# A change to a kernel

A Trainium2 kernel in raw Bass. Each change is traced through the code before it is run; then its result is given, and at the end why.

## The inputs

From the reference program:

~~~python
kernel_name = 'mk_seq_preln_d2_jaxref_r8_9f075a'
~~~

The reference program's inputs, by name, type and shape:

~~~text
L0_attn_x: float32 [1, 1024, 512]
L0_attn_Wqkv: float32 [512, 384]
L0_attn_bqkv: float32 [384]
L0_attn_Wo: float32 [128, 512]
L0_attn_bo: float32 [512]
L0_ffn_w1: float32 [1792, 512]
L0_ffn_mean_w1: float32 [1792, 512]
L0_ffn_w2: float32 [512, 1792]
L0_ffn_mean_w2: float32 [512, 1792]
L0_ffn_w3: float32 [1792, 512]
L0_ffn_mean_w3: float32 [1792, 512]
L1_attn_q_a_w: float32 [512, 192]
L1_attn_q_a_norm_w: float32 [192]
L1_attn_q_b_w: float32 [192, 6144]
L1_attn_kv_a_w: float32 [512, 128]
L1_attn_kv_a_norm_w: float32 [64]
L1_attn_kv_b_w: float32 [64, 8192]
L1_attn_o_w: float32 [4096, 512]
L1_attn_idx_wq_w: float32 [512, 2048]
L1_attn_idx_wk_w: float32 [512, 128]
L1_attn_idx_weights_w: float32 [512, 16]
L1_ffn_lora_A: float32 [8, 16, 512]
L1_ffn_lora_B: float32 [8, 512, 16]
L1_ffn_W: float32 [512, 512]
L1_ffn_bias: float32 [512]
L1_ffn_lora_weights: float32 [8]
~~~

## The kernel

This version passes the check below. Parts that the changes do not touch are left out, as marked.

~~~python
from contextlib import ExitStack
import numpy as np
import concourse.bass as bass
from concourse import mybir
F32 = mybir.dt.float32
F32R = mybir.dt.float32r
BF16 = mybir.dt.bfloat16
I8 = mybir.dt.int8
ALU = mybir.AluOpType
ACT = mybir.ActivationFunctionType
AXX = mybir.AxisListType.X
P = 128
S = 1024
HID = 512
NT = S // P
NK = HID // P
D0 = 128
INTER = 1792
NI = INTER // P
HEADS, NOPE, ROPE, VD = 32, 128, 64, 128
QKD = NOPE + ROPE
QR, KR = 192, 64
IDXH, IDXD, TOPK = 16, 128, 128
PAIRS = HEADS // 2
LATW = QR + KR + ROPE + IDXH
LORA_N, LORA_R, LORA_SCALE = 8, 16, 2.0
EPS = 1e-5
BIG = 1.0e30
FUTURE = -3.0e38
# ... lines 30 to 39 stand in the diff
W2_FROM = NI // 2
TRI = [P * (t * (t + 1) // 2) for t in range(NT + 1)]
INDEX_TILES = ((1, 2, 3), (4, 5), (6, 7))
INDEX_COLS = ((P, 512), (512, 768), (768, 1024))
STEPS = 3 * IDXH
PAIR_AT = {24: 0, 28: 1, 32: 2, 34: 3, 37: 4, 39: 5, 42: 6, 44: 7}
LATER = len(PAIR_AT)
TAIL_ORDER = [(_step[0], int(_step[1:])) for _step in
              "P8 F0 F1 P9 F2 F3 P10 P11 M0 P12 L0 M1 P13 L1 M2 P14 L2 M3 P15 L3".split()]
TAIL_ACT = {8: "F0 F1", 9: "F2 F3", 11: "E0 E1", 12: "R0 E2", 13: "R1 E3", 14: "R2", 15: "R3"}
# ... lines 50 to 57 stand in the diff
    T20 T21 S2+ C0+ S3+ T22 T23 Q2+ C1+ T0+ Q3+ S4+ V3 T1+ S5+ S6+ C2+ S7+ T2+ T3+ C3+ Y0 T4+ Y1 T5+ Y2 S8+ T6+
    T7+ S9+ Y3"""
ACT_ORDER = """T10 T11 V0 T12 R0+ S11 S12 S13 T13 V1 T14 T15 S14 T16 T17 S15 T18 V2 T19 R1+ T20 T21 S0+ S1+ T22 W0 T23 S2+
    S3+ T0+ V3 T1+ R2+ W1 S4+ S5+ T2+ S6+ T3+ S7+ T4+ R3+ T5+ T6+ S8+ T7+ S9+ T8+ S10+ T9+"""
POOL_ORDER = """S8 S9 G0+ S10 S11 S12 R0+ G1+ S13 S14 S15 R1+ S0+ S1+ W0 S2+ G2+ S3+ W1 G3+ S4+ S5+ R2+ S6+ R3+ S7+"""
def steps(order, period):
    for step in order.split():
# ... lines 65 to 73 left out
NORM_ORDER = "T0 T1 T2 L0 T3 L1 L2 T4 T5 L3 T6 L4 T7 L5 L6 L7"
NORM_EVICT = "T0 T1 T2 L0 T3 L1 R T4 L2 T5 L3 T6 L4 T7 L5 L6 L7"
GROUPS = []
for _i in range(16):
    GROUPS.append([])
    for _c in range(1 if _i % NT < 4 else 2):
        GROUPS[_i].append((_c, sum(map(len, GROUPS))))
NG = sum(map(len, GROUPS))
GROUP = [(_i, _c, min(4, _i % NT + 1 - 4 * _c)) for _i in range(16) for _c, _g in GROUPS[_i]]
def build(nc, x_in, wqkv, bqkv, wo, bo, w1, m1, w2, m2, w3, m3, qa, qan, qb, kva, kvan, kvb, ow,
          iwq, iwk, iww, lA, lB, lW, lbias, lcoef, cos_q, sin_q, cos_k, sin_k, out,
          wq_d, wuvo_d, wfin_d):
    ctx = ExitStack()
    with ctx:
        def sem(name):
            return ctx.enter_context(nc.semaphore(name))
        def sbin(scope, name, shape, dt=F32):
            return scope.enter_context(nc.sbuf_tensor(name, shape, dt))
        def sb(name, shape, dt=F32):
            return sbin(ctx, name, shape, dt)
        x = sb("x", [P, NT * HID])
        xn_h = sb("xn_h", [P, NK, S], F32R)
        xn_l = sb("xn_l", [P, NK, S], F32R)
        ident = sb("ident", [P, P])
        ones = sb("ones", [P, P])
        stats = sb("stats", [P, NT * 6])
        mv = sb("mv", [P, NT, 2])
        rs_var = sb("rs_var", [P, 16])
        rs_sqrt = sb("rs_sqrt", [P, 16])
# ... lines 103 to 106 left out
        row_bc = sb("row_bc", [P, HID])
        n_scope = ExitStack()
        xn_t = sbin(n_scope, "xn_t", [P, 2, HID])
        n_scope.close()
        oT = sb("oT", [P, 2, HID], F32R)
        ps = ctx.enter_context(nc.psum_tensor("ps", [P, 8, 512], F32))
# ... lines 113 to 119 stand in the diff
        a_scope = ExitStack()
        qkT_h = sbin(a_scope, "qkT_h", [P, 2, S], F32R)
        qkT_l = sbin(a_scope, "qkT_l", [P, 2, S], F32R)
        v_h = sbin(a_scope, "v_h", [P, NT, D0], F32R)
        v_l = sbin(a_scope, "v_l", [P, NT, D0], F32R)
        bq_col = sbin(a_scope, "bq_col", [P, 2])
        bv_bc = sbin(a_scope, "bv_bc", [P, D0])
        wo_h = sbin(a_scope, "wo_h", [P, HID], F32R)
# ... lines 128 to 137 stand in the diff
        weff = sbin(f_scope, "weff", [P, 3, 512])
        wc = sbin(f_scope, "wc", [P, 2, 2, 2, 512], F32R)
        wc_h, wc_l = wc[:, :, 0], wc[:, :, 1]
        w2_h = sbin(f_scope, "w2_h", [P, 2, 512], F32R)
# ... lines 142 to 144 left out
        f_scope.close()
        xn1 = p0[:, 0:2, :].rearrange("p a s -> p (a s)").rearrange("p (t n) -> p t n", t=4)
        weff2 = (weff[:, 2, :], p0[:, 2, 0:512])
        w_scope.close()
        l_scope = ExitStack()
# ... lines 150 to 155 left out
        i_scope = ExitStack()
# ... lines 157 to 192 left out
        lW_sb = sbin(r_scope, "lW_sb", [P, NK, HID])
        wf0 = sbin(r_scope, "wf0", [P, HID])
        pr_even = sbin(r_scope, "pr_even", [P, 2, 512 + HID], F32R)
        pr_buf = (pr_even[:], pr_hl[:])
        wf = (wf0[:], lB_sb[:].rearrange("p k n -> p (k n)"))
        r_scope.close()
        i_scope.close()
        h_scope = ExitStack()
# ... lines 201 to 205 left out
        wuvo_h = sbin(h_scope, "wuvo_h", [P, 2, HID], F32R)
        wuvo_l = sbin(h_scope, "wuvo_l", [P, 2, HID], F32R)
# ... lines 208 to 216 left out
        wfin_h, wfin_l = (t[:].rearrange("p a s -> p (a s)").rearrange("p (k n) -> p k n", k=NK)
                          for t in (qc_h[0], qc_l[0]))
        h_scope.close()
# ... lines 220 to 232 stand in the diff
        ff_we, ff_tr, ff_hi, ff_lo = sems("ff_", "we tr hi lo")
        ff_we2, ff_tr2, ff_w2 = sems("ff_", "we2 tr2 w2")
        ff_gate, ff_up, ff_silu, ff_mul = sems("ff_", "gate up silu mul")
        fd_whi, fd_w, fd_hhi, fd_h, fd_mm, ff_y, ff_x = sems("fd_", "whi w hhi h mm y x")
        lt_ld, lt_w, lt_mm, lt_ev, lt_norm, lt_tr, lt_hi, lt_lo = sems("lt_", "ld w mm ev norm tr hi lo")
        lt_rot, lt_v = sems("lt_", "rot v")
        ik_ld, ik_w, ik_mm, ik_hi, ik_lo = sems("ik_", "ld w mm hi lo")
        ix_wh, ix_w, ix_q, ix_qhi, ix_qlo, ix_s, ix_r, ix_acc, ix_mask = sems("ix_", "wh w q qhi qlo s r acc mask")
        tk_max, tk_rep, tk_mask, tk_last = sems("tk_", "max rep mask last")
        pr_t, pr_tev, pr_mm, pr_out_w, pr_ev, pr_z, pr_sp = sems("pr_", "t tev mm out ev z sp")
        pr_ldq, pr_ldo = sems("pr_ldq", "0 1"), sems("pr_ldo", "0 1")
        pr_st = sems("pr_st", "0 1")
        pr_pe = sem("pr_pe")
        hd_ldq, hd_ldu = sems("hd_ldq", "0 1"), sems("hd_ldu", "0 1")
        hd_go, hd_wz, hd_q, hd_ev, hd_mc, hd_rc, hd_rot, hd_qhi, hd_qlo = sems("hd_", "go wz q ev mc rc rot qhi qlo")
        hd_s, hd_max, hd_exp, hd_rec, hd_p, hd_tr, hd_hi, hd_lo = sems("hd_", "s max exp rec p tr hi lo")
        hd_o, hd_ocp, hd_of, hd_ohi, hd_olo, hd_y, hd_x = sems("hd_", "o ocp of ohi olo y x")
        en_ld, en_tb, en_bt, en_mm, en_f, en_hi, en_lo, en_st = sems("en_", "ld tb bt mm f hi lo st")
        en_bias, en_y, en_o, en_c = sems("en_", "bias y o c")
        block = ctx.enter_context(nc.Block())
        def reach(e, signal, count):
            if count > 0:
                e.wait_ge(signal, count)
# ... lines 256 to 258 left out
        def f(ap):
            return ap.bitcast(F32)
        def mm3(pe, dst, lh, ll, rh, rl, start, stop):
            pe.matmul(dst, lh, rl, start=start, stop=False)
            pe.matmul(dst, ll, rh, start=False, stop=False)
            return pe.matmul(dst, lh, rh, start=False, stop=stop)
        def tile(t):
            return slice(t * P, (t + 1) * P)
        def xt(t):
            return x[:, t * HID:(t + 1) * HID]
        def two_banks(b, w=1024):
            return ps[:, b:b + 2, :].rearrange("p a n -> p (a n)")[:, 0:w]
        def index_tiles(step):
            phase, head = divmod(step, IDXH)
            tiles = INDEX_TILES[phase]
            first = IDXH * sum(map(len, INDEX_TILES[:phase])) + head * len(tiles)
# ... lines 275 to 288 left out
        def wt_chunk(chunk):
            m = min(chunk // NI, 2)
            return m, chunk - NI * m, 512 if m < 2 else 448
        def ring(chunk):
            slot, width = RING[chunk][0], wt_chunk(chunk)[2]
            return wring[:, slot, 0:width] if slot < 3 else row_bc[:, 0:width]
        def w2_chunk(g):
            return base[2][:].rearrange("p (c n) -> p c n", c=NK)[:, :, tile(g)]
        def norm_buf(l, t):
            return xn1[:, t % 4, :] if l == 1 else xn_t[:, t % 2, :]
        def norm_bank(l, t):
            return ps[:, t % 2 if l != 1 else t if t < 4 else 6 + t % 2, :]
        def h_chunk(g, half):
            return base[half][:, g * 512:(g + 1) * 512]
        def row(v, n, parts=P):
            return v.rearrange("(a n) -> a n", a=1).broadcast_to([parts, n])
# ... lines 305 to 318 stand in the diff
                rows, mrows = (a.rearrange("(c p) n -> p c n", p=P) for a in pairs[m])
                dst = base[m][:, s * width:(s + 1) * width]
                slot = ring(chunk)
                if m < 2:
                    ws, ms = rows[:, s, :], mrows[:, s, :]
                else:
# ... lines 325 to 336 stand in the diff
            for a, w, src in ((0, QR, qa), (QR, KR + ROPE, kva), (QR + KR + ROPE, IDXH, iww)):
                sp.dma_start(wlat_raw[:, :, a:a + w], src.rearrange("(k p) n -> p k n", p=P)).then_inc(lt_ld, 16)
            sp.wait_ge(ff_y, NT)
# ... lines 340 to 350 left out
            sp.dma_start(norm_bc[:, 0:QR], row(qan, QR)).then_inc(ld_l, 16)
            sp.dma_start(norm_bc[:, QR:QR + KR], row(kvan, KR)).then_inc(ld_l, 16)
            sp.dma_start(cosk[:], cos_k).then_inc(ld_l, 16)
            sp.dma_start(sink[:], sin_k).then_inc(ld_l, 16)
            sp.dma_start(cosq[:], cos_q).then_inc(ld_l, 16)
            sp.dma_start(sinq[:], sin_q).then_inc(ld_l, 16)
# ... lines 357 to 366 left out
            def load_final(part):
# ... lines 368 to 370 left out
                elif part < NK + LORA_N:
                    n = part - NK
                    sp.dma_start(lc_col[n * LORA_R:(n + 1) * LORA_R, :], row(lcoef[n:n + 1], 1, LORA_R)).then_inc(en_ld, 16)
# ... lines 374 to 386 left out
            def load_wq(pair):
                cols, slot = ds(pair * 256, 256), pair % 2
                for m, dst in enumerate((wq_h, wq_l)):
                    sp.dma_start(f(dst[:, slot, 0, :]), wq_d[m, 0:P, cols]).then_inc(hd_ldq[slot], 16)
                    sp.dma_start(f(dst[0:KR, slot, 1, :]), wq_d[m, P:QR, cols]).then_inc(hd_ldq[slot], 16)
                sp.dma_start(f(wq_h[KR:P, slot, 1, :]), wq_d[0, P:QR, cols]).then_inc(hd_ldq[slot], 16)
            def load_wuvo(pair):
                for m, dst in enumerate((wuvo_h, wuvo_l)):
                    sp.dma_start(f(dst[:, pair % 2, :]), wuvo_d[m, ds(pair * P, P), :]).then_inc(hd_ldu[pair % 2], 16)
# ... lines 396 to 437 left out
            for m, dst in enumerate((wfin_h, wfin_l)):
                sp.dma_start(f(dst).rearrange("p k n -> p (k n)"), wfin_d[m]).then_inc(ld_e, 16)
            sp.dma_start(row_bc[:], row(lbias, HID)).then_inc(ld_e, 16)
            meet(sp, 1)
            for t in range(NT):
                sp.wait_ge(en_o, t + 1)
                sp.dma_start(out[0, tile(t), :], xt(t)).then_inc(st_out, 16)
            sp.wait_ge(st_out, 16 * NT)
        @block.gpsimd
        def _(pool):
# ... lines 448 to 454 left out
            for chunk in range(WCHUNKS):
                m, s, width = wt_chunk(chunk)
                slot = ring(chunk)
                pool.wait_ge(ld_w[RING[chunk][0]], 32 * (RING[chunk][2] + 1))
                pool.tensor_tensor(slot, slot, base[m][:, s * width:(s + 1) * width], ALU.subtract).then_inc(wt_d, 1)
# ... lines 460 to 462 left out
            pool.tensor_tensor(wlat_l[:], wlat_raw[:], f(wlat_h[:]), ALU.subtract).then_inc(lt_w, 1)
# ... lines 464 to 466 left out
            pool.tensor_tensor(iwq_l[:, 1], iwq_raw[:, 2], f(iwq_h[:, 1]), ALU.subtract).then_inc(ik_w, 1)
# ... lines 468 to 471 left out
            def index_weights_lo(step):
                pool.wait_ge(ix_wh, step + 1)
                pool.tensor_tensor(iwq_l[:, step % 2], iwq_raw[:, step % 3], f(iwq_h[:, step % 2]),
                                   ALU.subtract).then_inc(ix_w, 1)
# ... lines 476 to 481 left out
            def index_lo(step):
                lo, hi = INDEX_COLS[step // IDXH]
                pool.wait_ge(ix_qhi, step + 1)
                pool.tensor_tensor(iqT_l[:, step % 2, 0:hi - lo], iq_f[:, step % 2, 0:hi - lo],
                                   f(iqT_h[:, step % 2, 0:hi - lo]), ALU.subtract).then_inc(ix_qlo, 1)
# ... lines 487 to 495 left out
            def lat_values():
# ... lines 497 to 502 left out
                pool.tensor_tensor(vt[:, :, 1], lv, f(vt[:, :, 0]), ALU.subtract).then_inc(lt_v, 1)
# ... lines 504 to 515 left out
            for step in range(STEPS):
# ... lines 517 to 522 left out
                if step == 1:
                    pool.wait_ge(lt_ev, NT)
                    pool.wait_ge(ld_l, 16 * 6)
# ... lines 526 to 546 left out
            def rotate_lo(p, i):
# ... lines 548 to 550 left out
                pool.tensor_tensor(qc_l[p % 2][:, h, c], rop[:, i % 2, 0, :], f(qc_h[p % 2][:, h, c]),
                                   ALU.subtract).then_inc(hd_qlo, 1)
            for kind, i in TAIL_ORDER:
                if kind == "P":
                    split_pair(i)
                elif kind == "F":
                    pool.wait_ge(en_hi, i + 1)
                    pool.tensor_tensor(wfin_l[:, i, :], wf[i % 2], f(wfin_h[:, i, :]), ALU.subtract).then_inc(en_lo, 1)
                elif kind == "M":
# ... lines 560 to 565 left out
                    pool.tensor_tensor(rop[:, i % 2, 0, :], rop[:, i % 2, 0, :], rop[:, i % 2, 1, :], ALU.subtract)\
# ... lines 567 to 569 left out
            def head_period(period):
                for kind, i, p in steps(POOL_ORDER, period):
                    if kind == "S":
                        w = (i % NT + 1) * P
                        pool.wait_ge(hd_rec, 8 * p + i // 2 + 1)
                        pool.tensor_scalar(pm[:, i % 4, 0:w], pm[:, i % 4, 0:w], smx[:, 32 + i:33 + i], 0.0,
                                           ALU.mult, ALU.add).then_inc(hd_p, 1)
# ... lines 577 to 580 left out
                    else:
                        c = slice(512 * i, 512 * i + 512)
                        pool.wait_ge(hd_ohi, 2 * p + i + 1)
                        pool.tensor_tensor(ol_l[:, p % 2, c], ol_f[:, i, :], f(ol_h[:, p % 2, c]), ALU.subtract)\
# ... lines 585 to 588 left out
            pool.wait_ge(ld_e, 48)
            for t in range(NT):
                pool.wait_ge(ln_xn, NT * 3 + t + 1)
                pool.tensor_tensor(xt(t), xt(t), row_bc[:], ALU.add).then_inc(en_bias, 1)
        @block.scalar
        def _(act):
# ... lines 595 to 601 stand in the diff
                act.activation(xn_h[:, :, tile(t)], norm_bank(l, t).rearrange("p (k s) -> p k s", k=NK),
                               COPY).then_inc(ln_hi, 1)
            chunks = list(range(WCHUNKS))
            def weight_chunk():
                chunk = chunks.pop(0)
                m, s, width = wt_chunk(chunk)
                slot = ring(chunk)
                act.wait_ge(wt_d, chunk + 1)
                act.activation(sgn[m][:, s * width:(s + 1) * width], slot, ACT.Sign)
# ... lines 611 to 629 stand in the diff
                act.activation(wc_h[:, g % 2, k, :], ps[:, 4 + k, :], COPY).then_inc(ff_hi, 1)
            def weight_down(g):
# ... lines 632 to 652 stand in the diff
                        sqrt(1, 4)
                        weight_hi(0, 0)
# ... lines 655 to 662 stand in the diff
            act.activation(table[:, 1:2], ones[:, 0:1], ACT.Silu)
            for t in range(4, NT):
                norm_hi(1, t)
            def gate_silu(g, half):
                act.wait_ge(ff_gate, 2 * g + half + 1)
                reach(act, ff_mul, 2 * (g - 1) + half + 1)
                act.activation(xn_t[:, half, :], ps[:, half, :], ACT.Silu).then_inc(ff_silu, 1)
            def down_hi(g):
                reach(act, fd_mm, g - 1)
                act.wait_ge(ff_w2, g + 1)
                act.activation(w2_h[:, g % 2, :].rearrange("p (c n) -> p c n", c=NK), w2_chunk(g), COPY)\
                    .then_inc(fd_whi, 1)
                for half in range(2):
                    act.wait_ge(ff_mul, 2 * g + half + 1)
                    act.activation(hT_h[:, g % 2, 512 * half:512 * half + 512], h_chunk(g, half), COPY)\
                        .then_inc(fd_hhi, 1)
            for g in range(NI):
                if g + 1 < NI:
# ... lines 681 to 683 left out
                if g + 1 < NI:
                    weight_hi(g + 1, 1)
                for _ in range(DOWN_CHUNKS.get(g, 0)):
                    weight_chunk()
# ... lines 688 to 695 left out
            def index_weights_hi(step):
# ... lines 697 to 700 left out
                act.activation(iwq_h[:, step % 2], iwq_raw[:, step % 3], COPY).then_inc(ix_wh, 1)
            for step in NORM_EVICT.split():
                t = int(step[1:] or 0)
                if step[0] == "T":
                    act.wait_ge(ln_tr, NT * 2 + t + 1)
                    act.activation(xn_h[:, :, tile(t)], ps[:, t % 2, :].rearrange("p (k s) -> p k s", k=NK),
                                   COPY).then_inc(ln_hi, 1)
                elif step[0] == "L":
                    act.wait_ge(lt_mm, t + 1)
                    act.activation(lat[:, t, :], ps[:, 2 + t % 4, 0:LATW], COPY).then_inc(lt_ev, 1)
# ... lines 711 to 713 left out
            for b in range(2):
                act.wait_ge(ik_mm, b + 1)
                act.activation(ikT_h[:, b * 512:(b + 1) * 512], ps[:, b, :], COPY).then_inc(ik_hi, 1)
            def lat_hi(t):
                act.wait_ge(lt_tr, t + 1)
                act.activation(latT_h[:, :, tile(t)], ps[:, 6 + t % 2, 0:3 * P].rearrange("p (k s) -> p k s", k=3),
                               COPY).then_inc(lt_hi, 1)
            def index_hi(step):
# ... lines 722 to 724 left out
                act.activation(iqT_h[:, step % 2, 0:hi - lo], ps[:, step % 2, 0:hi - lo], COPY).then_inc(ix_qhi, 1)
# ... lines 726 to 729 left out
            def pair_transposed(j):
# ... lines 731 to 733 left out
                act.activation(kvbT[:].rearrange("p a n -> p (a n)"), ps[:, bank, 0:4 * KR], COPY).then_inc(pr_tev, 1)
                act.wait_ge(pr_t, 2 * j + 2)
                act.activation(qbT[:].rearrange("p a n -> p (a n)"), ps[:, bank + 1, 0:2 * QR], COPY).then_inc(pr_tev, 1)
# ... lines 737 to 742 left out
            def pair_evict(j):
# ... lines 744 to 749 left out
                act.activation(pr_out[:, j % 2, 512:1024], ps[:, pair_bank(j) + 1, :], COPY).then_inc(pr_out_w, 1)
            def pair_hi(j):
                act.wait_ge(pr_out_w, j + 1)
                reach(act, pr_st[j % 2], 48 * (j // 2))
                act.activation(pr_buf[j % 2][:, 0, :], pr_out[:, j % 2, :], COPY).then_inc(pr_ev, 1)
# ... lines 755 to 775 left out
            def rotate_hi(p, i):
                h, n = divmod(i, 2)
                act.wait_ge(hd_rot, 4 * p + i + 1)
                act.activation(qc_h[p % 2][:, h, 512 * n:512 * n + 512], rop[:, i % 2, 0, :],
                               COPY).then_inc(hd_qhi, 1)
            def rotate_evict(i):
# ... lines 782 to 785 left out
                act.activation(rop[KR:P, i % 2, 1, :], ps[0:KR, i, :], COPY).then_inc(hd_ev, 1)
            def final_evict(k):
                act.wait_ge(en_mm, k + 1)
                reach(act, en_lo, k - 1)
                act.activation(wf[k % 2], ps[:, FINAL_BANKS[k], :], COPY).then_inc(en_f, 1)
                act.activation(wfin_h[:, k, :], ps[:, FINAL_BANKS[k], :], COPY).then_inc(en_hi, 1)
            act.wait_ge(en_ld, 16 * (2 + NK + LORA_N))
            act.activation(lc2_col[:], lc_col[:], COPY, scale=LORA_SCALE).then_inc(en_c, 1)
# ... lines 794 to 816 left out
            def head_period(period):
                for kind, i, p in steps(ACT_ORDER, period):
# ... lines 819 to 823 left out
                    elif kind == "T":
                        tq, c, nk = GROUP[i]
                        dst = pTa_h[:] if tq % NT < 4 else pTx_h
                        act.wait_ge(hd_tr, NG * p + i + 1)
                        act.activation(dst[:, 4 * c:4 * c + nk, tile(tq % 4)],
                                       ps[:, 4 + i % 2, 0:nk * P].rearrange("p (k s) -> p k s", k=nk),
                                       COPY).then_inc(hd_hi, 1)
                    elif kind == "V":
                        h, b = divmod(i, 2)
                        mine, other = slice(KR * h, KR * h + KR), slice(KR * (1 - h), KR * (1 - h) + KR)
                        act.wait_ge(hd_o, 4 * p + i + 1)
                        reach(act, hd_olo, 2 * (p - 1) + b + 1)
                        act.activation(ol_f[mine, b, :], ps[other, 6, :], COPY).then_inc(hd_ocp, 1)
                    elif kind == "W":
                        act.wait_ge(hd_of, 4 * p + i + 3)
                        reach(act, hd_y, 4 * p)
                        act.activation(ol_h[:, p % 2, 512 * i:512 * i + 512], ol_f[:, i, :], COPY).then_inc(hd_ohi, 1)
# ... lines 841 to 845 left out
            sqrt(6, NT)
            for t in range(NT):
                norm_hi(3, t)
        @block.vector
        def _(dve):
            def rsqrt(k, n, first=0):
# ... lines 852 to 860 stand in the diff
                dve.drain()
                dve.tensor_tensor(q, q, v, ALU.mult)
                dve.drain()
                dve.tensor_scalar(q, q, -0.5, 1.5, ALU.mult, ALU.add)
                dve.drain()
                dve.tensor_tensor(r, r, q, ALU.mult)
                dve.drain()
            def split(hi, lo, src):
                dve.tensor_copy(hi, src)
# ... lines 870 to 879 stand in the diff
                dve.tensor_scalar(rs_var[:, 0:NT], mv[:, :, 1], EPS, None, ALU.add)
                rsqrt(k, NT)
            def norm_lo(l, t):
                dve.wait_ge(ln_hi, NT * l + t + 1)
                dve.tensor_tensor(xn_l[:, :, tile(t)], norm_bank(l, t).rearrange("p (k s) -> p k s", k=NK),
                                  f(xn_h[:, :, tile(t)]), ALU.subtract).then_inc(ln_lo, 1)
            def norm_scale(l, t):
                if t >= (4 if l == 1 else 2):
                    dve.wait_ge(ln_tr, NT * l + t - (3 if l == 1 else 1))
                dve.tensor_scalar(norm_buf(l, t), xt(t), mv[:, t, 0:1], rs_out[:, t:t + 1],
                                  ALU.subtract, ALU.mult).then_inc(ln_xn, 1)
            def half_norm(k, first):
                dve.drain()
                for t in range(first, first + 4):
                    dve.bn_aggr(mv[:, t, :], stats[:, 6 * t:6 * t + 6])
# ... lines 895 to 931 stand in the diff
                dve.tensor_scalar(coef[:, m:m + 1], coef[:, m:m + 1], 1.0 / (INTER * HID), None, ALU.mult)
                dve.drain()
            def effective(s, k):
                dve.scalar_tensor_tensor(weff[:, k, :], sgn[k][:, ds(s * 512, 512)], coef[:, k:k + 1],
                                         base[k][:, ds(s * 512, 512)], ALU.mult, ALU.add).then_inc(ff_we, 1)
            def effective_down(s):
                reach(dve, ff_tr2, s - 1)
                sg, bs, dst = (a.rearrange("p (c n) -> p c n", c=NK) for a in (sgn[2][:], base[2][:], weff2[s % 2]))
                dve.scalar_tensor_tensor(dst, sg[:, :, ds(s * P, P)], coef[:, 2:3], bs[:, :, ds(s * P, P)],
                                         ALU.mult, ALU.add).then_inc(ff_we2, 1)
            def weight_lo(g, k):
                dve.wait_ge(ff_hi, 2 * g + k + 1)
                dve.tensor_tensor(wc_l[:, g % 2, k, :], ps[:, 4 + k, :], f(wc_h[:, g % 2, k, :]),
                                  ALU.subtract).then_inc(ff_lo, 1)
# ... lines 946 to 952 stand in the diff
                    effective(0, 0)
                    means(1, NI, 2 * NI)
                    effective(0, 1)
                    half_norm(1, 0)
                    for t in range(4):
                        norm_scale(1, t)
                    weight_lo(0, 0)
                    weight_lo(0, 1)
                if kind == "S":
# ... lines 962 to 964 left out
                    dve.tensor_scalar(sm0[:, NT + i:NT + i + 1], sm0[:, i:i + 1], -float(D0) ** -0.5, None, ALU.mult)\
                        .then_inc(at_max, 1)
                elif kind == "T":
                    for c in range(2):
                        dve.wait_ge(at_hi, 2 * i + c + 1)
                        dst = (slice(None), slice(4 * c, 4 * c + 4), tile(i % 4))
                        dve.tensor_tensor(pTx_l[dst], ps[:, 4 + c, :].rearrange("p (k s) -> p k s", k=4),
                                          f(pTx_h[dst]), ALU.subtract).then_inc(at_lo, 1)
                elif kind == "O":
                    dve.wait_ge(at_ohi, i + 1)
                    dve.tensor_tensor(oT[:, 1, :], ps[:, 6, :], f(oT[:, 0, :]), ALU.subtract).then_inc(at_ot, 1)
                    dve.reciprocal(sm0[:, 3 * NT + 4 * i:3 * NT + 4 * i + 4], sm0[:, 2 * NT + 4 * i:2 * NT + 4 * i + 4])
                    dve.drain()
                    if i == 1:
                        for t in range(4):
                            norm_lo(1, t)
                else:
                    dve.wait_ge(at_y, i + 1)
                    dve.scalar_tensor_tensor(xt(i), ps[:, 7 - i % 2, :], sm0[:, 3 * NT + i:3 * NT + i + 1], xt(i),
                                             ALU.mult, ALU.add).then_inc(at_x, 1)
# ... lines 985 to 996 left out
            def gate_mul(g, half):
                dve.wait_ge(ff_silu, 2 * g + half + 1)
                dve.wait_ge(ff_up, 2 * g + half + 1)
                dve.tensor_tensor(h_chunk(g, half), ps[:, 2 + half, :], xn_t[:, half, :], ALU.mult).then_inc(ff_mul, 1)
            def down_lo(g):
# ... lines 1002 to 1005 left out
                for half in range(2):
                    c = slice(512 * half, 512 * half + 512)
                    dve.wait_ge(fd_hhi, 2 * g + half + 1)
# ... lines 1009 to 1027 left out
            def down_add(i):
                dve.wait_ge(ff_y, i + 1)
                dve.tensor_tensor(xt(i), xt(i), ps[:, i, :], ALU.add).then_inc(ff_x, 1)
# ... lines 1031 to 1059 left out
            for b in range(2):
                c = slice(512 * b, 512 * b + 512)
                dve.wait_ge(ik_hi, b + 1)
                dve.tensor_tensor(ikT_l[:, c], ps[:, b, :], f(ikT_h[:, c]), ALU.subtract).then_inc(ik_lo, 1)
# ... lines 1064 to 1084 left out
            def lat_work(step):
# ... lines 1086 to 1089 left out
                elif step == 2:
                    lat_squares(QR, KR)
                    lat_means(1, KR)
                    dve.drain().then_inc(rs_v, 1)
                elif step == 4:
                    newton(5, 16)
                    dve.wait_ge(ld_l, 16 * 6)
# ... lines 1097 to 1102 left out
                elif LAT_AT <= step < LAT_AT + NT:
# ... lines 1104 to 1109 left out
                    dve.tensor_tensor(latT_h[KR:P, 1, tile(t)], src[KR:P, P:2 * P],
                                      f(latT_h[KR:P, 1, tile(t)]), ALU.subtract).then_inc(lt_lo, 1)
# ... lines 1112 to 1151 left out
            def output_add(i, bank, last):
                dve.tensor_tensor(xt(i), xt(i), ps[:, bank, :], ALU.add).then_inc(hd_x, 1)
# ... lines 1154 to 1156 left out
            def head_period(period):
                for kind, i, p in steps(DVE_ORDER, period):
# ... lines 1159 to 1172 left out
                    elif kind == "T":
# ... lines 1174 to 1177 left out
                        dve.tensor_tensor(dl[at], ps[:, 4 + i % 2, 0:nk * P].rearrange("p (k s) -> p k s", k=nk),
                                          f(dh[at]), ALU.subtract).then_inc(hd_lo, 1)
                    elif kind == "V":
# ... lines 1181 to 1183 left out
                        dve.tensor_tensor(ol_f[r, b, :], ps[r, 6, :], ol_f[r, b, :], ALU.add).then_inc(hd_of, 1)
# ... lines 1185 to 1196 left out
            norm_stats(3, 6)
            for t in range(NT + 2):
                if t < NT:
                    norm_scale(3, t)
                if 1 <= t <= NT:
                    norm_lo(3, t - 1)
                if t >= 2:
                    dve.wait_ge(en_bias, t - 1)
                    dve.wait_ge(en_y, t - 1)
                    dve.tensor_tensor(xt(t - 2), xt(t - 2), ps[:, 2 + (t + 1) % 2, :], ALU.add).then_inc(en_o, 1)
        @block.tensor
        def _(pe):
# ... lines 1209 to 1219 left out
            pe.wait_ge(at_w, 1)
            for u in range(4):
                m, n = divmod(u, 2)
                c = slice(512 * n, 512 * n + 512)
                for k in range(NK):
# ... lines 1225 to 1237 stand in the diff
                    pe.wait_ge(ff_lo, 2 * (g - 1) + k + 1)
                for c in range(NK):
                    last = pe.transpose(ps[:, 4 + k, tile(c)], weff[:, k, tile(c)], ident[:])
                last.then_inc(ff_tr, 1)
            def transposes_down(g):
                pe.wait_ge(ff_we2, g + 1)
                reach(pe, ff_w2, g - 1)
# ... lines 1245 to 1257 stand in the diff
                        last = mm3(pe, ps[:, 2 * (i % 2) + n, :], qkT_h[:, 0, tile(i)], qkT_l[:, 0, tile(i)],
                                   qkT_h[:, 1, c], qkT_l[:, 1, c], True, True)
                    last.then_inc(at_s, 1)
# ... lines 1261 to 1275 stand in the diff
                    for k in range(NT):
                        if i == 1 and k == 5:
                            transposes(0, 0)
                            transposes(0, 1)
                        last = mm3(pe, ps[:, 6, :], v_h[:, k, :], v_l[:, k, :], pTx_h[:, k, :], pTx_l[:, k, :],
                                   k == 0, k == NT - 1)
                    last.then_inc(at_o, 1)
                    if i == 1:
                        for t in range(4):
# ... lines 1285 to 1290 stand in the diff
                        True, True).then_inc(at_y, 1)
            def project(g, k, half, done):
                tokens = slice(512 * half, 512 * half + 512)
                pe.wait_ge(ff_lo, 2 * g + k + 1)
                if g == 0:
                    pe.wait_ge(ln_lo, NT + 4 * half + 4)
                if k == 0:
                    reach(pe, ff_silu, 2 * (g - 1) + half + 1)
                else:
                    reach(pe, ff_mul, 2 * (g - 1) + half + 1)
                for c in range(NK):
                    last = mm3(pe, ps[:, 2 * k + half, :], wc_h[:, g % 2, k, tile(c)], wc_l[:, g % 2, k, tile(c)],
                               xn_h[:, c, tokens], xn_l[:, c, tokens], c == 0, c == NK - 1)
# ... lines 1304 to 1312 left out
            for g in range(1, NI):
                for k, done in ((0, ff_gate), (1, ff_up)):
                    if g + 1 < NI:
# ... lines 1316 to 1330 left out
            for g in range(NI - 2):
                for i in DOWN_FIRST if g == 0 else range(NT):
                    if g == 0:
                        if i == 7:
                            pe.wait_ge(ff_w2, NI)
                        elif i < 4:
                            pe.wait_ge(ff_mul, 2 * (NI - 1) + i % 2 + 1)
                    last = down(g, i)
                last.then_inc(fd_mm, 1)
            for i in range(NT):
                down(NI - 2, i)
                down(NI - 1, i).then_inc(ff_y, 1)
# ... lines 1343 to 1383 left out
            def index_scores(step):
                par, first = step % 2, INDEX_COLS[step // IDXH][0]
# ... lines 1386 to 1485 left out
            def head_period(period):
                for kind, i, p in steps(PE_ORDER, period):
# ... lines 1488 to 1534 left out
                    elif kind == "Y":
                        half = 1 - p % 2
                        pe.wait_ge(hd_olo, 2 * p + half + 1)
# ... lines 1538 to 1556 left out
            for t in range(NT + 1):
                if t < NT:
                    norm_tile(3, t)
                if t:
                    if t == 1:
                        pe.wait_ge(ld_e, 48)
# ... lines 1563 to 1574 left out
def rope_tables():
# ... lines 1576 to 1579 left out
    ones, zero = np.ones((ROPE // 2, S), np.float32), np.zeros((ROPE // 2, S), np.float32)
# ... lines 1581 to 1584 left out
def kernel(**inputs):
# ... lines 1586 to 1589 left out
    for name, a in [(n, inputs[n]) for n in _INS] + list(rope_tables().items()):
        a = np.ascontiguousarray(a)
        arrays[f"in_{name}"] = a
        args.append(nc.dram_tensor(f"in_{name}", a.shape, F32, kind="ExternalInput").ap())
    args.append(nc.dram_tensor("out", (1, S, HID), F32, kind="ExternalOutput").ap())
    for name, shape in (("wq", (2, QR, PAIRS * 256)), ("wuvo", (2, PAIRS * P, HID)),
                        ("wfin", (2, P, NK * HID))):
        args.append(nc.dram_tensor(name, shape, F32).ap())
    build(nc, *args)
    return _run(nc, [arrays], core_ids=[0]).results[0]["out"]
~~~

## The check

Each version is built for the chip and then run in the instruction-level simulator with its race detector on. The run must end, and the outputs must be finite and agree with the reference within bounds. A version can fail by a data race, a semaphore race, a deadlock, NaN or inf, wrong values, a read of memory that it has not written, or a refusal by the build. The simulator fills memory that was never written with NaN and refuses most reads of bytes that still belong to an earlier tile.

## Change 1, to the kernel above

~~~diff
--- before.py
+++ after.py
@@ -30,10 +30,9 @@
 TAKEN = -3.3e38
 LIFT, SHRINK = 3.2e38, 1.0e-8
 WCHUNKS = 2 * NI + 16
-ROW_FREE = 9
 RING = []
 for _c in range(WCHUNKS):
-    _slot = _c % 3 if _c < ROW_FREE else (_c - ROW_FREE) % 4
+    _slot = _c % 4
     _users = [_n for _n in range(_c) if RING[_n][0] == _slot]
     RING.append((_slot, _users[-1] if _users else None, len(_users)))
 DOWN_CHUNKS = {0: 2, 1: 3, 2: 3, 3: 3, 4: 3, 5: 2}
@@ -50,8 +49,12 @@
 LAT_AT = 9
 def ds(start, size):
     return bass.ds(start, size)
-ATT_ORDER = [(_step[0], int(_step[1:])) for _step in
-             "S0 S1 S2 T0 S3 T1 S4 T2 S5 T3 S6 O0 T4 Y0 Y1 S7 Y2 T5 Y3 T6 T7 O1 Y4 Y5 Y6 Y7".split()]
+def items(order):
+    return [(step[0], int(step[1:])) for step in order.split()]
+ATT_PE = items("S0 S1 V0 V1 V2 V3 S2 V4 V5 V6 V7 T0 S3 T1 S4 T2 S5 T3 S6 O0 T4 S7 Y0 Y1 T5 Y2 T6 Y3 T7 O1 "
+               "Y4 Y5 Y6 Y7")
+ATT_ACT = items("S0 S1 C2 V0 C1 S2 C1 V1 T0 C1 T1 S3 T2 S4 C1 T3 S5 C1 S6 C1 O0 T4 C1 S7 T5 C1 T6 C1 T7 O1")
+ATT_DVE = items("S0 S1 W0 V0 S2 B0 V1 T0 S3 T1 S4 T2 S5 T3 S6 B4 O0 T4 S7 Y0 Y1 T5 Y2 T6 Y3 T7 O1 Y4 Y5 Y6 Y7")
 PE_ORDER = """T9 Q0+ S11 T10 V0 S12 T11 Q1+ T12 S13 T13 V1 T14 S14 T15 S15 T16 T17 V2 S0+ T18 T19 S1+ Q2+ T20 T21 S2+ S3+
     T22 T23 Q3+ S4+ T0+ V3 T1+ T2+ S5+ S6+ T3+ S7+ Y0 Y1 T4+ T5+ Y2 S8+ S9+ T6+ T7+ Y3 S10+ T8+"""
 DVE_ORDER = """C4 S10 T8 Q0+ T9 T10 S11 T11 V0 S12 T12 C5 S13 Q1+ C6 T13 V1 T14 S14 T15 S15 T16 T17 C7 S0+ T18 T19 S1+ V2
@@ -113,7 +116,14 @@
         pTx_h = xn_h[:].rearrange("p k s -> p (k s)").rearrange("p (b q) -> p b q", q=512)
         pTx_l = xn_l[:].rearrange("p k s -> p (k s)").rearrange("p (b q) -> p b q", q=512)
         w_scope = ExitStack()
-        base = [sbin(w_scope, f"base{m}", [P, NI * 512]) for m in range(3)]
+        base = [sbin(w_scope, f"base{m}", [P, NI * 512]) for m in range(2)]
+        q_scope = ExitStack()
+        attn_raw = sbin(q_scope, "attn_raw", [P, NK * 3 * D0 + HID])
+        bo_bc = sbin(q_scope, "bo_bc", [P, HID])
+        wqkv_h = sbin(q_scope, "wqkv_h", [P, NK, 3 * D0], F32R)
+        wqkv_l = sbin(q_scope, "wqkv_l", [P, NK, 3 * D0], F32R)
+        q_scope.close()
+        base.append(sbin(w_scope, "base2", [P, NI * 512]))
         sgn = [sbin(w_scope, f"sgn{m}", [P, NI * 512], I8) for m in range(3)]
         absum = sbin(w_scope, "absum", [P, WCHUNKS])
         coef = sbin(w_scope, "coef", [P, 3])
@@ -128,10 +138,6 @@
         wo_l = sbin(a_scope, "wo_l", [P, HID], F32R)
         sm0 = sbin(a_scope, "sm0", [P, 4 * NT])
         wring = sbin(a_scope, "wring", [P, 3, 512])
-        q_scope = ExitStack()
-        wqkv_h = sbin(q_scope, "wqkv_h", [P, NK, 3 * D0], F32R)
-        wqkv_l = sbin(q_scope, "wqkv_l", [P, NK, 3 * D0], F32R)
-        q_scope.close()
         p0 = sbin(a_scope, "p0", [P, 3, S])
         a_scope.close()
         f_scope = ExitStack()
@@ -220,13 +226,14 @@
         l_scope.close()
         def sems(prefix, names):
             return [sem(prefix + n) for n in names.split()]
-        ld_x, ld_a, ld_l, ld_e = sems("ld_", "x a l e")
+        ld_a, ld_l, ld_e = sems("ld_", "a l e")
+        ld_x = sems("ld_x", "0 1")
         ix_slot = sems("ix_", "ld0 ld1 ld2")
-        ld_w, row_free = sems("ld_w", "0 1 2 3"), sem("row_free")
+        ld_w = sems("ld_w", "0 1 2 3")
         consts, phase, st_out = sem("consts"), sem("phase"), sem("st_out")
         ln_xn, ln_tr, ln_hi, ln_lo = sems("ln_", "xn tr hi lo")
         rs_v, rs_s = sems("rs_", "v s")
-        at_w, at_proj, at_q, at_qkv, at_v = sems("at_", "w proj q qkv v")
+        at_rv, at_rs, at_w, at_proj, at_q, at_qkv, at_vhi, at_v, at_b = sems("at_", "rv rs w proj q qkv vhi v b")
         at_s, at_max, at_exp, at_tr, at_hi, at_lo = sems("at_", "s max exp tr hi lo")
         at_o, at_ohi, at_ot, at_y, at_x = sems("at_", "o ohi ot y x")
         wt_d, wt_abs, wt_tot = sems("wt_", "d abs tot")
@@ -305,14 +312,14 @@
         @block.sync
         def _(sp):
             for t in range(NT):
-                sp.dma_start(xt(t), x_in[0, tile(t), :]).then_inc(ld_x, 16)
-            sp.dma_start(base[2][:, 0:NK * 3 * D0].rearrange("p (k n) -> p k n", k=NK),
+                sp.dma_start(xt(t), x_in[0, tile(t), :]).then_inc(ld_x[t // 4], 16)
+            sp.dma_start(attn_raw[:, 0:NK * 3 * D0].rearrange("p (k n) -> p k n", k=NK),
                          wqkv.rearrange("(k p) n -> p k n", p=P)).then_inc(ld_a, 16)
-            sp.dma_start(base[2][:, 2048:2048 + HID], wo).then_inc(ld_a, 16)
             with nc.allow_non_contiguous_dma(reason="a small bias column"):
                 sp.dma_start(bq_col[:], bqkv[0:2 * D0].rearrange("(a p) -> p a", p=P)).then_inc(ld_a, 16)
             sp.dma_start(bv_bc[:], row(bqkv[2 * D0:3 * D0], D0)).then_inc(ld_a, 16)
-            sp.dma_start(row_bc[:], row(bo, HID)).then_inc(ld_a, 16)
+            sp.dma_start(attn_raw[:, NK * 3 * D0:], wo).then_inc(ld_a, 16)
+            sp.dma_start(bo_bc[:], row(bo, HID)).then_inc(ld_a, 16)
             pairs = ((w1, m1), (w3, m3), (w2, m2))
             for chunk in range(WCHUNKS):
                 m, s, width = wt_chunk(chunk)
@@ -325,12 +332,12 @@
                     c = slice((s % 4) * 448, (s % 4) * 448 + 448)
                     ws, ms = rows[:, s // 4, c], mrows[:, s // 4, c]
                 if chunk == 2 * NI:
-                    sp.wait_ge(at_w, 1)
+                    sp.wait_ge(at_w, 2)
+                    sp.wait_ge(at_proj, 6)
+                    sp.wait_ge(at_b, 2)
                 number, last, _ = RING[chunk]
                 if last is not None:
                     sp.wait_ge(wt_abs, last + 1)
-                elif number == 3:
-                    sp.wait_ge(row_free, 1)
                 sp.dma_start(dst, ms).then_inc(ld_w[number], 16)
                 sp.dma_start(slot, ws).then_inc(ld_w[number], 16)
             sp.wait_ge(ff_up, 2 * NI)
@@ -595,7 +602,7 @@
             COPY = ACT.Copy
             def sqrt(k, n, first=0):
                 c = slice(first, first + n)
-                act.wait_ge(rs_v, k + 1)
+                act.wait_ge(rs_v, k)
                 act.activation(rs_sqrt[:, c], rs_var[:, c], ACT.Sqrt).then_inc(rs_s, 1)
             def norm_hi(l, t):
                 act.wait_ge(ln_tr, NT * l + t + 1)
@@ -611,19 +618,25 @@
                 act.drain()
                 act.activation(slot, slot, ACT.Abs, accum_out=absum[:, chunk:chunk + 1])
                 act.drain().then_inc(wt_abs, 1)
-            sqrt(0, NT)
-            for t in range(NT):
-                norm_hi(0, t)
-                if t >= 1:
-                    weight_chunk()
+            for half in range(2):
+                act.wait_ge(at_rv, half + 1)
+                c = slice(4 * half, 4 * half + 4)
+                act.activation(rs_sqrt[:, c], rs_var[:, c], ACT.Sqrt).then_inc(at_rs, 1)
+                for t in range(4 * half, 4 * half + 4):
+                    norm_hi(0, t)
+                    if t >= 4:
+                        weight_chunk()
+            for _ in range(4):
+                weight_chunk()
             for u in range(4):
                 act.wait_ge(at_proj, u + 1)
                 if u >= 2:
                     act.wait_ge(at_qkv, u - 1)
                 act.activation(xn_t[:, u % 2, :], ps[:, u, :], ACT.Identity,
                                bias=bq_col[:, u // 2:u // 2 + 1]).then_inc(at_q, 1)
-                weight_chunk()
-            for _ in range(6):
+                if u < 2:
+                    weight_chunk()
+            for _ in range(3):
                 weight_chunk()
             def weight_hi(g, k):
                 act.wait_ge(ff_tr, 2 * g + k + 1)
@@ -632,21 +645,25 @@
                 act.wait_ge(ff_tr2, g + 1)
                 act.activation(w2_chunk(g), ps[:, 6 + g % 2, :].rearrange("p (c n) -> p c n", c=NK), COPY)\
                     .then_inc(ff_w2, 1)
-            for kind, i in ATT_ORDER:
+            for kind, i in ATT_ACT:
                 if kind == "S":
                     act.wait_ge(at_max, i + 1)
                     act.activation(p0[:, i % 3, :], two_banks(2 * (i % 2)), ACT.Exp,
                                    bias=sm0[:, NT + i:NT + i + 1], scale=float(D0) ** -0.5,
                                    accum_out=sm0[:, 2 * NT + i:2 * NT + i + 1])
                     act.drain().then_inc(at_exp, 1)
-                    weight_chunk()
+                elif kind == "C":
+                    for _ in range(i):
+                        weight_chunk()
+                elif kind == "V":
+                    act.wait_ge(at_proj, 5 + i)
+                    act.activation(v_h[:, 4 * i:4 * i + 4, :], ps[:, 6 + i, :].rearrange("p (k s) -> p k s", k=4), COPY)\
+                        .then_inc(at_vhi, 1)
                 elif kind == "T":
                     for c in range(2):
                         act.wait_ge(at_tr, 2 * i + c + 1)
                         act.activation(pTx_h[:, 4 * c:4 * c + 4, tile(i % 4)],
                                        ps[:, 4 + c, :].rearrange("p (k s) -> p k s", k=4), COPY).then_inc(at_hi, 1)
-                    if i in (4, 5):
-                        weight_chunk()
                 elif kind == "O":
                     if i == 1:
                         act.activation(table[:, 0:1], ones[:, 0:1], ACT.Sqrt)
@@ -655,8 +672,6 @@
                         weight_hi(0, 1)
                     act.wait_ge(at_o, i + 1)
                     act.activation(oT[:, 0, :], ps[:, 6, :], COPY).then_inc(at_ohi, 1)
-                    if i == 0:
-                        weight_chunk()
             for t in range(4):
                 norm_hi(1, t)
             sqrt(2, 4, 4)
@@ -852,9 +867,11 @@
                 dve.drain().then_inc(rs_v, 1)
                 newton(k, n, first)
             def newton(k, n, first=0):
+                dve.wait_ge(rs_s, k)
+                root(n, first)
+            def root(n, first):
                 c = slice(first, first + n)
                 v, r, q = rs_var[:, c], rs_out[:, c], rs_tmp[:, c]
-                dve.wait_ge(rs_s, k + 1)
                 dve.reciprocal(r, rs_sqrt[:, c])
                 dve.drain()
                 dve.tensor_tensor(q, r, r, ALU.mult)
@@ -870,10 +887,6 @@
                 dve.drain()
                 return dve.tensor_tensor(lo, src, f(hi), ALU.subtract)
             def norm_stats(l, k):
-                for t in range(NT if l == 0 else 0):
-                    dve.wait_ge(ld_x, 16 * NT)
-                    dve.bn_stats(stats[:, 6 * t:6 * t + 6], xt(t))
-                dve.drain()
                 for t in range(NT):
                     dve.bn_aggr(mv[:, t, :], stats[:, 6 * t:6 * t + 6])
                 dve.drain()
@@ -895,37 +908,44 @@
                 dve.drain()
                 dve.tensor_scalar(rs_var[:, first:first + 4], mv[:, first:first + 4, 1], EPS, None, ALU.add)
                 rsqrt(k, 4, first)
-            def norm(l, k):
-                norm_stats(l, k)
-                for t in range(NT):
-                    norm_scale(l, t)
-                    if t >= 1:
-                        norm_lo(l, t - 1)
-                norm_lo(l, NT - 1)
+            raw = attn_raw[:, 0:NK * 3 * D0].rearrange("p (k n) -> p k n", k=NK)
+            def first_norm(half):
+                c = slice(4 * half, 4 * half + 4)
+                dve.wait_ge(ld_x[half], 64)
+                for t in range(4 * half, 4 * half + 4):
+                    dve.bn_stats(stats[:, 6 * t:6 * t + 6], xt(t))
                 dve.drain()
-            norm(0, 0)
-            dve.wait_ge(ld_a, 80)
-            raw = base[2][:, 0:NK * 3 * D0].rearrange("p (k n) -> p k n", k=NK)
-            split(wqkv_h[:], wqkv_l[:], raw)
-            split(wo_h[:], wo_l[:], base[2][:, 2048:2048 + HID])
+                for t in range(4 * half, 4 * half + 4):
+                    dve.bn_aggr(mv[:, t, :], stats[:, 6 * t:6 * t + 6])
+                dve.drain()
+                dve.tensor_scalar(rs_var[:, c], mv[:, c, 1], EPS, None, ALU.add)
+                dve.drain().then_inc(at_rv, 1)
+                dve.wait_ge(at_rs, half + 1)
+                root(4, 4 * half)
+            first_norm(0)
+            for t in range(4):
+                norm_scale(0, t)
+                if t >= 1:
+                    norm_lo(0, t - 1)
+            first_norm(1)
+            for t in range(4, NT):
+                norm_scale(0, t)
+                norm_lo(0, t - 1)
+                if t == 4:
+                    dve.wait_ge(ld_a, 80)
+                split(wqkv_h[:, t - 4, :], wqkv_l[:, t - 4, :], raw[:, t - 4, :])
+            norm_lo(0, NT - 1)
             dve.drain().then_inc(at_w, 1)
-            for t in range(NT):
-                dve.tensor_tensor(xt(t), xt(t), row_bc[:], ALU.add)
-            dve.drain().then_inc(row_free, 1)
             for u in range(4):
                 m, n = divmod(u, 2)
                 c = slice(512 * n, 512 * n + 512)
                 dve.wait_ge(at_q, u + 1)
                 split(qkT_h[:, m, c], qkT_l[:, m, c], xn_t[:, u % 2, :])
                 dve.drain().then_inc(at_qkv, 1)
-            for b in range(2):
-                dve.wait_ge(at_proj, 5 + b)
-                tmp = xn_t[:, b, :].rearrange("p (k s) -> p k s", k=4)
-                for i in range(4):
-                    dve.tensor_tensor(tmp[:, i, :], ps[:, 4 + b, tile(i)], bv_bc[:], ALU.add)
-                dve.drain()
-                split(v_h[:, 4 * b:4 * b + 4, :], v_l[:, 4 * b:4 * b + 4, :], tmp)
-                dve.drain().then_inc(at_v, 1)
+            def values(b):
+                dve.wait_ge(at_vhi, b + 1)
+                dve.tensor_tensor(v_l[:, 4 * b:4 * b + 4, :], ps[:, 6 + b, :].rearrange("p (k s) -> p k s", k=4),
+                                  f(v_h[:, 4 * b:4 * b + 4, :]), ALU.subtract).then_inc(at_v, 1)
             def means(m, a, b):
                 dve.tensor_reduce(coef[:, m:m + 1], ps[:, 7, a:b], AXX, ALU.add)
                 dve.drain()
@@ -946,7 +966,19 @@
             def row_stats(i):
                 dve.wait_ge(at_x, i + 1)
                 dve.bn_stats(stats[:, 6 * i:6 * i + 6], xt(i))
-            for kind, i in ATT_ORDER:
+            for kind, i in ATT_DVE:
+                if kind == "V":
+                    values(i)
+                    continue
+                if kind == "W":
+                    split(wo_h[:], wo_l[:], attn_raw[:, NK * 3 * D0:])
+                    dve.drain().then_inc(at_w, 1)
+                    continue
+                if kind == "B":
+                    for t in range(i, i + 4):
+                        dve.tensor_tensor(xt(t), xt(t), bo_bc[:], ALU.add)
+                    dve.drain().then_inc(at_b, 1)
+                    continue
                 if kind == "O" and i == 1:
                     dve.wait_ge(wt_tot, 1)
                     means(0, 0, NI)
@@ -1225,13 +1257,14 @@
                     last = mm3(pe, ps[:, u, :], wqkv_h[:, k, tile(m)], wqkv_l[:, k, tile(m)],
                                xn_h[:, k, c], xn_l[:, k, c], k == 0, k == NK - 1)
                 last.then_inc(at_proj, 1)
-            for t in range(NT):
+            def value_tile(t):
+                dst = ps[:, 6 + t // 4, tile(t % 4)]
+                pe.matmul(dst, ones[0:1, :], bv_bc[0:1, :], start=True, stop=False)
                 for k in range(NK):
-                    last = mm3(pe, ps[:, 4 + t // 4, tile(t % 4)], xn_h[:, k, tile(t)], xn_l[:, k, tile(t)],
-                               wqkv_h[:, k, tile(2)], wqkv_l[:, k, tile(2)], k == 0, k == NK - 1)
+                    last = mm3(pe, dst, xn_h[:, k, tile(t)], xn_l[:, k, tile(t)],
+                               wqkv_h[:, k, tile(2)], wqkv_l[:, k, tile(2)], False, k == NK - 1)
                 if t % 4 == 3:
                     last.then_inc(at_proj, 1)
-            pe.wait_ge(at_qkv, 4)
             def transposes(g, k):
                 pe.wait_ge(ff_we, 2 * g + k + 1)
                 if g:
@@ -1245,13 +1278,18 @@
                 for c in range(NK):
                     last = pe.transpose(ps[:, 6 + g % 2, tile(c)], weff2[g % 2][:, tile(c)], ident[:])
                 last.then_inc(ff_tr2, 1)
-            for kind, i in ATT_ORDER:
+            for kind, i in ATT_PE:
+                if kind == "V":
+                    value_tile(i)
+                    continue
                 if kind == "T" and i == 7:
                     pe.wait_ge(wt_abs, 2 * NI)
                     pe.wait_ge(at_x, 3)
                     pe.matmul(ps[:, 7, 0:2 * NI], ones[:], absum[:, 0:2 * NI], start=True, stop=True).then_inc(wt_tot, 1)
                 if kind == "S":
-                    if i >= 2:
+                    if i == 0:
+                        pe.wait_ge(at_qkv, 4)
+                    elif i >= 2:
                         pe.wait_ge(at_exp, i - 1)
                     for n in range(2):
                         c = slice(512 * n, 512 * n + 512)
@@ -1261,15 +1299,13 @@
                 elif kind == "T":
                     pe.wait_ge(at_exp, i + 1)
                     for c in range(2):
-                        if i == 0:
-                            pe.wait_ge(at_v, c + 1)
-                        else:
-                            pe.wait_ge(at_lo, 2 * i + c - 1)
+                        reach(pe, at_lo, 2 * i + c - 1 if i else 0)
                         for k in range(4):
                             last = pe.transpose(ps[:, 4 + c, tile(k)], p0[:, i % 3, tile(4 * c + k)], ident[:])
                         last.then_inc(at_tr, 1)
                 elif kind == "O":
                     pe.wait_ge(at_lo, 8 * (i + 1))
+                    pe.wait_ge(at_v, 2)
                     if i:
                         pe.wait_ge(at_ot, i)
                         pe.wait_ge(at_x, 4)
@@ -1285,6 +1321,8 @@
                             norm_tile(1, t)
                 else:
                     pe.wait_ge(at_ot, i // 4 + 1)
+                    if i == 0:
+                        pe.wait_ge(at_w, 2)
                     if i >= 2:
                         pe.wait_ge(at_x, i - 1)
                     mm3(pe, ps[:, 7 - i % 2, :], oT[:, 0, tile(i % 4)], oT[:, 1, tile(i % 4)], wo_h[:], wo_l[:],
~~~

### Trace

1. The hunks, in order.
 - `_slot = _c % 4`: `row_bc` (slot 3) joins the ring from chunk 3, and `ROW_FREE` goes.
 - `ATT_ORDER` becomes `ATT_PE`, `ATT_ACT` and `ATT_DVE`, with new kinds V, W, B and C.
 - `base[2]` is allocated later, over a closed scope of `attn_raw`, `bo_bc`, `wqkv_h`, `wqkv_l`; the old `q_scope` beside `p0` goes.
 - Semaphores: `ld_x` becomes two; `row_free` goes; `at_rv`, `at_rs`, `at_vhi`, `at_b` come.
 - SP: loads go to the new buffers, and chunk 28 waits on three signals.
 - ACT: `sqrt` waits one less; the first norm runs in halves; the `weight_chunk()` calls are moved; V evicts banks 6 and 7.
 - DVE: `root`, `first_norm`, `values`, W and B; `newton` waits one less.
 - PE: `value_tile` seeds the bias by a one-row matmul; V, S0, T, O and Y0 get changed waits.

2. Ring. Chunks 0 to 3 take slots 0 to 3 with `last` None; chunk 4 has last 0, chunk 27 last 23, chunk 43 last 39. Does slot 3 collide with the old bias? The bias now goes to `bo_bc`, so `row_bc` has no other early use in the printed lines. The Pool engine's wait `32 * (RING[chunk][2] + 1)` follows the same table. The `row_free` wait and its increment left together.

3. Scope overlay. `attn_raw` is 4·384+512 = 2048 words, `bo_bc` 512, `wqkv_h` and `wqkv_l` 1536 each: 5632 words, against 7168 for `base2`. The overlay fits and the later offsets do not move. Can a chunk-28 DMA overwrite a live operand? `sp.wait_ge(at_w, 2)` covers both splits of `attn_raw`, `at_proj` 6 covers PE's last use of `wqkv_*`, and `at_b` 2 covers both reads of `bo_bc`. Each signal is on the finishing instruction or on a drain. That closes the overlay.

4. Loads. `ld_a` collects wqkv, bq, bv, wo and bo: five times 16 is 80, matching `dve.wait_ge(ld_a, 80)` at t = 4. PE reads `bv_bc` only after `at_w` 1, which follows that wait. `ld_x[half]` gets four times 16 = 64, and DVE waits for the full 64, as the Trainium skill's DMA page requires when several DMAs share a semaphore.

5. First norm. DVE raises `at_rv` to 1, ACT takes the root and raises `at_rs` to 1, DVE goes on. DVE does scale 0 to 3 with lo 0 to 2, then raises `at_rv` to 2; ACT has finished hi 0 to 3 by then or does so without DVE's help. For t = 4, `norm_scale` waits `ln_tr` 3. No cycle appears in the printed lines. `rs_v` now has one increment fewer, and `sqrt` waits `k` while `newton` waits `rs_s` at `k`: sqrt(1,4) waits for 1, which is the first remaining increment. The numbering agrees.

6. Values. Bank 6 takes tiles 0 to 3, bank 7 tiles 4 to 7. Each `value_tile` opens with `start=True`. Does that clear spoil a neighbour? The clear removes bits and not data over the bank, by the Trainium skill's PSUM page; tile 0's group is finished before tile 1 opens, so its sums stay. The one-row matmul gives 1·bv on each token partition, and the rest accumulates. ACT reads bank 6 after `at_proj` 5, DVE after `at_vhi` 1; PE's next write there is O0, after `at_v` 2. Y0 uses bank 7 later still. No bank conflict here.

7. Aliasing. `pTx_h` lies over `xn_h`. ACT's T0 writes it after `at_tr`, and PE issues T0 after V7, while matmuls complete in order, so the value reads are over. The dropped `at_v` wait at T0 protected banks 4 and 5, which values no longer use. `oT` overlays `xn_t`, but `values` no longer uses `xn_t`.

8. Weight chunks on ACT. `weight_chunk` pops one chunk and raises `wt_abs` by one. PE holds this line before T7:
 `pe.wait_ge(wt_abs, 2 * NI)`, with NI = 14, so 28.
 Does ACT supply 28 before it needs PE's T7? Old count: 7 in the norm loop, 4 in the u loop, 6 after it, 8 at S, 2 at T4 and T5, 1 at O0: 28, exactly enough.
 New count: the half loop calls it only for t = 4 to 7, 4; `for _ in range(4)`, 8; u = 0 and 1, 10; `for _ in range(3)`, 13.
 `ATT_ACT` then holds C2 (15), and single C1 items after V0 (16), S2 (17), T0 (18), S4 (19), S5 (20), S6 (21), T4 (22), T5 (23) and T6 (24).
 The kinds S, T and O no longer call `weight_chunk()`. The total is 24.

9. Can another increment raise `wt_abs` to 28? The only printed increment is `act.drain().then_inc(wt_abs, 1)` inside `weight_chunk`. The old attention phase needed none from elsewhere, since its calls sum to 28 on their own, and `DOWN_CHUNKS` sums to 16, making 44 = `WCHUNKS`. The edited ACT part is printed in full up to O1. The next calls stand in the `for g in range(NI)` loop, after the attention items on the same in-order ACT queue.

10. Follow the stop. ACT completes the C1 after T6 with `wt_abs` at 24, then meets T7 and waits `at_tr` 15. PE's T7 transposes, which raise it, stand behind the wait for 28. ACT cannot pass T7 to reach further chunks. DVE's T7 waits `at_hi` 15, from ACT. The cycle is ACT on PE on ACT. SP and Pool only load and subtract ahead; neither raises `wt_abs`.

11. Other places before that. PE's S0 takes `at_qkv` 4, and ACT's u loop is fed by the projections ahead of it. DVE's W0 raises `at_w` to 2 long before Y0 asks for it. B0 and B4 precede the matching Y adds, with a drain between. The semaphores come to about 145, against the 256 on the core, of which some are reserved. No earlier fault shows.

12. Weighing. The overlay and the value banks are closed by printed waits, and the halved norm shows no cycle in the printed lines. The chunk count is short by four on every schedule, with PE waiting for 28 and ACT able to give 24 before it needs PE. The forecast is a hang at T7 of the attention phase, with no output to compare.

Verdict before the run: it deadlocks (chance of passing: 3 in 100).

### Result

The version deadlocked.

~~~text
DeadlockException: Deadlock detected!
simulate(): machine quiescent with 32 timeline(s) still parked — deadlock:
  core 0 I-149: parked on SemWait { wait: SyncWait { sync_type: semaphore, id: 142, ant_name: Some("wt_abs"), wait_mode: sem_ge_imm, wait_value: Some(25), wait_reg: None }, receive_overhead_ns: 0 }
  core 0 I-2138: parked on SemWait { wait: SyncWait { sync_type: semaphore, id: 133, ant_name: Some("at_tr"), wait_mode: sem_ge_imm, wait_value: Some(15), wait_reg: None }, receive_overhead_ns: 8 }
  core 0 I-5278: parked on SemWait { wait: SyncWait { sync_type: semaphore, id: 134, ant_name: Some("at_hi"), wait_mode: sem_ge_imm, wait_value: Some(15), wait_reg: None }, receive_overhead_ns: 7 }
[cut]
~~~

## Trying a fix

Steps 8 to 10 found it. `at_tr` 15 is ACT's T7 and `at_hi` 15 DVE's. `wt_abs` 25 is SP's ring wait for chunk 28, confirming 24; PE's 28 is not in the cut message. `ATT_ACT` owes four more chunks before T7.

~~~diff
--- before.py
+++ after.py
@@ -54,5 +54,5 @@
 ATT_PE = items("S0 S1 V0 V1 V2 V3 S2 V4 V5 V6 V7 T0 S3 T1 S4 T2 S5 T3 S6 O0 T4 S7 Y0 Y1 T5 Y2 T6 Y3 T7 O1 "
                "Y4 Y5 Y6 Y7")
-ATT_ACT = items("S0 S1 C2 V0 C1 S2 C1 V1 T0 C1 T1 S3 T2 S4 C1 T3 S5 C1 S6 C1 O0 T4 C1 S7 T5 C1 T6 C1 T7 O1")
+ATT_ACT = items("S0 S1 C2 V0 C1 S2 C1 V1 C1 T0 C1 T1 C1 S3 C1 T2 C1 S4 C1 T3 S5 C1 S6 C1 O0 T4 C1 S7 T5 C1 T6 C1 T7 O1")
 ATT_DVE = items("S0 S1 W0 V0 S2 B0 V1 T0 S3 T1 S4 T2 S5 T3 S6 B4 O0 T4 S7 Y0 Y1 T5 Y2 T6 Y3 T7 O1 Y4 Y5 Y6 Y7")
 PE_ORDER = """T9 Q0+ S11 T10 V0 S12 T11 Q1+ T12 S13 T13 V1 T14 S14 T15 S15 T16 T17 V2 S0+ T18 T19 S1+ Q2+ T20 T21 S2+ S3+
~~~

The C items now sum to 15, so 13 + 15 gives 28 before ACT's T7, and `DOWN_CHUNKS` takes the other 16 of 44. Chunks 0 to 27 need only the ring, SP and Pool, never a later attention step, so the added items close no new cycle. What remains is a fault after T7 that the hang hid, in the O1 transition or the chunk-28 loads over the overlay; their printed waits hold, so a pass is likely. Chance of passing: 88 in 100.

The patched version passed the check.

The run confirms that four more C items end the hang and that no second failing fault lay behind it; the patched version was not run on a chip. The patch cures the fault, adds no wait beyond the one on `wt_d` inside each added `weight_chunk` call, and gives up no part of the change. With `DOWN_CHUNKS` the calls again total 44, so no other printed place needs mending.

## Why change 1 failed

The rule comes from the code: the increments that can come before the waiter goes on, from whatever engine, must reach the waited value; here all of them come from ACT. `pe.wait_ge(wt_abs, 2 * NI)` stands unchanged before PE's T7. Before the change the calls on ACT summed to exactly that value by then, with none to spare. The Trainium skill's page on debugging hangs lists unsatisfiable semaphore waits as a cause, so a chip would hang too (not run).

The trace in hindsight. The forecast was right, by the right cause; steps 8 to 10 decided it, and they hold. Step 1 lists V among PE's changed waits, though `value_tile` holds no wait; the verdict does not rest on that. Step 5 limits itself to printed lines, since the body of `norm_tile` is left out; the stop at T7 shows that the halved norm did not hang first, and the pass of the patched version bears out the closed overlay and value banks of steps 3 and 6.

To carry over. When a change redistributes calls that raise a semaphore over a new per-engine order, recount every call ahead of the point where that engine needs the waiter, add what other engines can raise without the waiter, and compare the total with the waited value.
